# A change to a kernel

A Trainium2 kernel in Tile for eight cores. Each change is traced through the code before it is run; then its result is given, and at the end why.

## The inputs

From the reference program:

~~~python
kernel_name = 'mk_seq_preln_d1_jaxref_r8_0cb931'
~~~

The reference program's inputs, by name, type and shape, before any split over the cores:

~~~text
L0_attn_x: bfloat16 [4, 512, 128]
L0_attn_W_B: bfloat16 [128, 128]
L0_attn_b_B: bfloat16 [128]
L0_attn_W_C: bfloat16 [128, 128]
L0_attn_b_C: bfloat16 [128]
L0_attn_W_dt1: bfloat16 [128, 32]
L0_attn_b_dt1: bfloat16 [32]
L0_attn_W_dt2: bfloat16 [32, 128]
L0_attn_b_dt2: bfloat16 [128]
L0_attn_omega_base: bfloat16 [128]
L0_attn_D: bfloat16 [128]
L0_attn_W_out: bfloat16 [128, 128]
L0_attn_b_out: bfloat16 [128]
L0_ffn_Wr: bfloat16 [8, 128]
L0_ffn_W1: bfloat16 [8, 512, 128]
L0_ffn_W2: bfloat16 [8, 128, 512]
L0_ffn_W3: bfloat16 [8, 512, 128]
~~~

## The kernel

This version passes the check below.

~~~python
import math
import concourse.bass as bass
from concourse import mybir
from concourse.libnrt import PhysicalAddress, get_dma_mask_from_physical, logical_to_physical_core_id
ACT = mybir.ActivationFunctionType
ALU = mybir.AluOpType
AX = mybir.AxisListType
ET = mybir.EngineType
F32 = mybir.dt.float32
BF = mybir.dt.bfloat16
FH = mybir.dt.float16
I32 = mybir.dt.int32
GROUPS = [list(range(8))]
RANKS = ("core_a", "core_b", "hbm")
MAGIC = 12582912.0
NE = 8
CAP = 72
NS = 7 * CAP
def input_shard_spec():
    return {
        "L0_attn_x": (("core_a", "core_b"), None, None),
        "L0_ffn_W1": (RANKS, None, None),
        "L0_ffn_W2": (RANKS, None, None),
        "L0_ffn_W3": (RANKS, None, None),
    }
def kernel(tc, ins, outs):
    nc = tc.nc
    out = outs[0]
    P = 128
    def row(name):
        return ins[name][:].rearrange("(o n) -> o n", o=1)
    with tc.tile_pool(name="c", bufs=1) as cp, tc.tile_pool(name="w", bufs=4) as wp, \
            tc.tile_pool(name="ps", bufs=2, space=bass.MemoryType.PSUM) as pp, \
            tc.tile_pool(name="p1", bufs=1, space=bass.MemoryType.PSUM) as p1, \
            tc.manual_schedule(engines={ET.PE, ET.DVE, ET.Activation, ET.Pool, ET.SP}):
        def ps(tag, dt=F32):
            t = pp.tile([P, 512], F32, name="ps_" + tag, tag=tag)
            return t if dt == F32 else t[:].bitcast(dt)
        mm = nc.tensor.matmul
        def add(o, l, r):
            mm(o, l, r, start=False, stop=True, skip_group_check=True)
        def load(t, src):
            nc.sync.dma_start(out=t, in_=src)
        def col(name):
            return ins[name][:].rearrange("(n o) -> n o", o=1)
        xt = cp.tile([P, 2, 2, P], BF, name="xt")
        load(xt[:], ins["L0_attn_x"][0].rearrange("(c p t) d -> p c t d", c=2, p=P))
        wd1 = cp.tile([P, 32], BF, name="wd1")
        load(wd1[:], ins["L0_attn_W_dt1"][:, :])
        wz = cp.tile([P, 2, P], BF, name="wz")
        nc.vector.memset(wz[:], 0.0)
        bz = cp.tile([P, 1], BF, name="bz")
        nc.vector.memset(bz[:], 0.0)
        nc.vector.memset(bz[32:33, :], 1.0)
        load(wz[0:32, 0], ins["L0_attn_W_dt2"][:, :])
        load(bz[0:32, :], col("L0_attn_b_dt1"))
        load(wz[32:33, 0], row("L0_attn_b_dt2"))
        load(wz[32:33, 1], row("L0_attn_b_B"))
        w13 = cp.tile([P, 2, 4, P], BF, name="w13")
        load(w13[:, 0], ins["L0_ffn_W1"][0].rearrange("(p b) d -> p b d", p=P))
        wb = cp.tile([P, P], BF, name="wb")
        load(wb[:], ins["L0_attn_W_B"][:, :])
        rows = cp.tile([1, 3, P], BF, name="rows")
        load(rows[:, 0], row("L0_attn_omega_base"))
        load(w13[:, 1], ins["L0_ffn_W3"][0].rearrange("(p b) d -> p b d", p=P))
        wr = cp.tile([NE, P], BF, name="wr")
        load(wr[:], ins["L0_ffn_Wr"][:, :])
        dcol = cp.tile([P, 2], BF, name="dcol")
        load(dcol[:, 0:1], col("L0_attn_D"))
        wo = cp.tile([P, P], BF, name="wo")
        load(wo[:], ins["L0_attn_W_out"][:, :])
        wc = cp.tile([P, P], BF, name="wc")
        load(wc[:], ins["L0_attn_W_C"][:, :])
        load(rows[:, 1], row("L0_attn_b_C"))
        w2n = cp.tile([P, 512], BF, name="w2n")
        load(w2n[:], ins["L0_ffn_W2"][0])
        load(rows[:, 2], row("L0_attn_b_out"))
        load(dcol[:, 1:2], col("L0_attn_b_out"))
        scr = cp.tile([P, 2], F32, name="scr")
        hpi = cp.tile([P, 1], F32, name="hpi")
        nc.vector.memset(hpi[:], math.pi / 2)
        ncap = cp.tile([1, 1], F32, name="ncap")
        nc.vector.memset(ncap[:], -float(CAP))
        nc.scalar.activation(out=scr[:, 0:1], in_=hpi[:], func=ACT.Softplus)
        nhalf = cp.tile([P, 2], F32, name="nhalf")
        nc.vector.memset(nhalf[:], -0.5)
        zer = cp.tile([1, 512], BF, name="zer")
        nc.vector.memset(zer[:], 0.0)
        win = cp.tile([P, 2, P], FH, name="win")
        zero = cp.tile([P, 512], FH, name="zero")
        nc.vector.memset(zero[:], 0.0)
        onb = cp.tile([P, 256], BF, name="onb")
        nc.gpsimd.memset(onb[:], 1.0)
        onh = cp.tile([P, P], FH, name="onh")
        def diag(name, dt, one, n=P):
            t = cp.tile([P, P], dt, name=name)
            nc.gpsimd.affine_select(out=t[0:n, 0:n], in_=one[0:n, 0:n], pattern=[[-1, n]], base=0, channel_multiplier=1,
                                    compare_op=ALU.is_equal, fill=0.0)
            return t
        idb = diag("idb", BF, onb)
        nc.gpsimd.memset(onh[:], 1.0)
        idh = diag("idh", FH, onh)
        def ramp(j, base):
            nc.gpsimd.affine_select(out=win[:, j], in_=onh[:], pattern=[[1, P]], base=base, channel_multiplier=-1,
                                    compare_op=ALU.is_ge, fill=0.0)
        strict, tri = win[:, 0], win[:, 1]
        ramp(0, -1)
        ramp(1, 0)
        def rsqrt(v, name):
            ve = cp.tile([P, 2], F32, name=name + "e")
            nc.vector.tensor_scalar(out=ve[:], in0=v, scalar1=1e-5, scalar2=None, op0=ALU.add)
            y = cp.tile([P, 2], F32, name=name)
            nc.gpsimd.tensor_tensor(out=y[:], in0=ve[:], in1=nhalf[:], op=ALU.pow)
            return y
        idle = p1.tile([P, 512], F32, name="idle")
        def busy(n, w=128, first=False, at=None):
            for _ in range(n):
                mm((idle if at is None else at)[:, 256:256 + w], onb[:, 0:P], onb[:, 0:1].to_broadcast([P, w]), start=first, stop=True, skip_group_check=True)
        busy(1, 256, True)
        pid = nc.partition_id(engines=[ET.DVE, ET.PE])
        half = pid % 2
        def own(a, j):
            return a[:, j].rearrange("p t f -> p (t f)")[:, bass.ds(half * P, P)]
        w13T = cp.tile([P, 2, 512], BF, name="w13T")
        w2T = cp.tile([P, 512], BF, name="w2T")
        wall13 = cp.tile([P, NE, 2, 512], BF, name="wall13")
        wall2 = cp.tile([P, NE, 512], BF, name="wall2")
        def wtrans(j):
            pt = ps("t", BF) if j != 1 else p1.tile([P, 512], F32, name="w3t", tag="m")[:].bitcast(BF)
            for b in range(4):
                src = w13[:, j, b] if j < 2 else w2n[:].rearrange("d (f b) -> d b f", b=4)[:, b]
                nc.tensor.transpose(pt[:, b * P:(b + 1) * P], src, idb[:])
            return pt[:, 0:512]
        busy(4, 256)
        busy(1)
        pv = ps("h", BF)
        nc.tensor.transpose(pv[0:32, 0:P], wd1[:], idb[:])
        wd1T = cp.tile([32, P], BF, name="wd1T")
        nc.scalar.copy(out=wd1T[:], in_=pv[0:32, 0:P])
        busy(2, 256)
        pw = ps("h")
        mm(pw[:, 0:P], wd1T[:], wz[0:32, 0], start=True, stop=True)
        w12 = cp.tile([P, P], FH, name="w12")
        nc.scalar.copy(out=w12[:], in_=pw[:, 0:P])
        busy(2, 256)
        busy(1)
        mv = cp.tile([P, 4, 2], F32, name="mv")
        xn = cp.tile([P, 2, 2, P], FH, name="xn")
        xnT = cp.tile([P, 2, 2, P], FH, name="xnT")
        st = cp.tile([P, 4, 6], F32, name="st")
        rstd = []
        for c in range(2):
            for k in (2 * c, 2 * c + 1):
                nc.vector.bn_stats(out=st[:, k], in_=xt[:, c, k % 2])
            for k in (2 * c, 2 * c + 1):
                nc.vector.bn_aggr(out=mv[:, k], in_=st[:, k])
            rstd.append(rsqrt(mv[:, 2 * c:2 * c + 2, 1], f"r{c}"))
        cc_ = tc.collective(replica_groups=GROUPS, shared_outs=[wall13[:], wall2[:]], sems=3)
        cc = cc_.__enter__()
        sw = cc.sems
        iot = cp.tile([P, NS], FH, name="iot")
        nc.gpsimd.iota(iot[:], pattern=[[1, NS]], base=1, channel_multiplier=0, allow_small_or_imprecise_dtypes=True)
        sid = cp.tile([P, 7], F32, name="sid")
        nc.gpsimd.iota(sid[:], pattern=[[-CAP, 7]], base=6 * CAP + 1, channel_multiplier=1, allow_small_or_imprecise_dtypes=True)
        brow = cp.tile([1, 7], FH, name="brow")
        nc.gpsimd.iota(brow[:], pattern=[[-CAP, 7]], base=6 * CAP + 1, channel_multiplier=0, allow_small_or_imprecise_dtypes=True)
        zbs = []
        pts = []
        for c in range(2):
            zb = ps("z")
            zbs.append(zb)
            mm(zb[:].rearrange("p (k t s) -> p k t s", k=2, t=2), bz[:].to_broadcast([P, P]),
               wz[:].unsqueeze(2).to_broadcast([P, 2, 2, P]), start=True, stop=True)
            if c:
                pom = ps("h")
                mm(pom[:, 0:P], onb[0:1, 0:P], rows[:, 0], start=True, stop=True)
            pt = ps("t", FH)
            for t in range(2):
                k = 2 * c + t
                nc.vector.tensor_scalar(out=xn[:, c, t], in0=xt[:, c, t], scalar1=mv[:, k, 0:1], scalar2=rstd[c][:, t:t + 1],
                                        op0=ALU.subtract, op1=ALU.mult)
                nc.tensor.transpose(pt[:, t * P:(t + 1) * P], xn[:, c, t], idh[:])
            nc.scalar.copy(out=xnT[:, c].rearrange("p t f -> p (t f)"), in_=pt[:, 0:256])
        omc = cp.tile([P, P], FH, name="omc")
        nc.vector.tensor_scalar(out=omc[:], in0=pom[:, 0:P], scalar1=1.0 / (2 * math.pi), scalar2=None, op0=ALU.mult)
        wst = cp.tile([NE, 6], F32, name="wst")
        nc.vector.bn_stats(out=wst[:], in_=wr[:])
        wmv = cp.tile([NE, 2], F32, name="wmv")
        nc.vector.bn_aggr(out=wmv[:], in_=wst[:])
        wrc = cp.tile([NE, P], FH, name="wrc")
        nc.vector.tensor_scalar(out=wrc[:], in0=wr[:], scalar1=wmv[:, 0:1], scalar2=None, op0=ALU.subtract)
        cs = cp.tile([P, 2, 2, 2, P], FH, name="cs")
        prd = cp.tile([P, 2, 2, 2, P], FH, name="prd")
        dw = cp.tile([P, 2, 2, P], FH, name="dw")
        con = cp.tile([P, 2, 2, P], FH, name="con")
        dt = cp.tile([P, 2, 2, P], FH, name="dt")
        kk = cp.tile([P, 2, 256], F32, name="kk")
        rr = cp.tile([P, 2, 2, P], F32, name="rr")
        ra = cp.tile([P, 2, 2, P], F32, name="ra")
        for c in range(2):
            zb = zbs[c]
            for t in range(2):
                add(zb[:, t * P:(t + 1) * P], xnT[:, c, t], w12[:])
            for t in range(2):
                add(zb[:, (2 + t) * P:(3 + t) * P], xnT[:, c, t], wb[:])
            nc.scalar.activation(out=dt[:, c].rearrange("p t s -> p (t s)"), in_=zb[:, 0:256], func=ACT.Softplus)
            if c == 0:
                nc.vector.tensor_copy(out=w13T[:, 0], in_=wtrans(0))
        pt3 = wtrans(1)
        nc.scalar.activation(out=scr[:, 1:2], in_=dt[:, 1, 0, 0:1], func=ACT.Silu)
        diagD = cp.tile([P, P], BF, name="diagD")
        nc.gpsimd.tensor_tensor(out=diagD[:], in0=idb[:], in1=dcol[:, 0:1].to_broadcast([P, P]), op=ALU.mult)
        xnTf = xnT[:].rearrange("p c t f -> p (c t f)")
        xtf = xt[:].rearrange("p c t f -> p (c t f)")
        phs = []
        def phase(c):
            ph = ps("h")
            phs.append(ph)
            phv = ph[:, 0:256].rearrange("p (t s) -> p t s", t=2)
            if c:
                for t in range(2):
                    mm(phv, onh[:], dw[:, 0, t].unsqueeze(1).to_broadcast([P, 2, P]), start=t == 0, stop=True, skip_group_check=True)
            mm(phv, tri, dw[:, c, 0].unsqueeze(1).to_broadcast([P, 2, P]), start=c == 0, stop=True, skip_group_check=True)
            add(ph[:, 0:P], strict, dw[:, c, 1])
            add(ph[:, P:256], tri, dw[:, c, 1])
        def content(c, eng):
            eng.tensor_tensor(out=con[:, c].rearrange("p t s -> p (t s)"), in0=zbs[c][:, 256:512], in1=xn[:, c].rearrange("p t s -> p (t s)"), op=ALU.mult)
        def rnd(c):
            nc.vector.tensor_scalar(out=kk[:, c], in0=phs[c][:, 0:256], scalar1=MAGIC, scalar2=MAGIC, op0=ALU.add, op1=ALU.subtract)
        def rem(c):
            nc.vector.tensor_tensor(out=rr[:, c].rearrange("p t s -> p (t s)"), in0=phs[c][:, 0:256], in1=kk[:, c], op=ALU.subtract)
        def mag(c):
            nc.vector.tensor_scalar(out=ra[:, c].bitcast(I32), in0=rr[:, c].bitcast(I32), scalar1=0x7FFFFFFF, scalar2=None, op0=ALU.bitwise_and)
        for c in range(2):
            nc.vector.tensor_tensor(out=dw[:, c], in0=dt[:, c], in1=omc[:].unsqueeze(1).to_broadcast([P, 2, P]), op=ALU.mult)
            phase(c)
            if c == 0:
                content(0, nc.vector)
        pp1 = ps("t", BF)
        nc.tensor.transpose(pp1[:, 0:P], wo[:], idb[:])
        for j in range(2):
            nc.tensor.transpose(pp1[:, (j + 1) * P:(j + 2) * P], own(xt, j), idb[:])
        pcT = ps("t")
        mm(pcT[:, 0:256], rows[:, 1], onb[0:1, 0:256], start=True, stop=True)
        for j in range(2):
            add(pcT[:, j * P:(j + 1) * P], wc[:], own(xnT, j))
        pys = [idle]
        def py_prep(j):
            pv = pys[j][:, 0:P]
            mm(pys[j][:], onh[:], zero[:], start=True, stop=True)
            add(pv, onb[0:1, 0:P], rows[:, 2])
            add(pv, idb[:], own(xt, j))
            add(pv, own(xnT, j), diagD[:])
        py_prep(0)
        rnd(0)
        gate = cp.tile([P, 1], F32, name="gate")
        nc.gpsimd.tensor_copy(out=gate[:], in_=kk[:, 0, 0:1])
        inc = [cc.remote_dma_broadcast_einops(wall13[:, :, 0], w13T[:, 0], remote_sem=sw[0], repeat="R p f -> S p R f")]
        rem(0)
        rnd(1)
        mag(0)
        rem(1)
        mag(1)
        for c in range(2):
            nc.scalar.activation(out=cs[:, c, :, 1], in_=rr[:, c], func=ACT.Sin, scale=6.283185)
            nc.scalar.activation(out=cs[:, c, :, 0], in_=ra[:, c], func=ACT.Sin, scale=-6.283185, bias=hpi[:])
        nc.scalar.copy(out=w13T[:, 1], in_=pt3)
        inc.append(cc.remote_dma_broadcast_einops(wall13[:, :, 1], w13T[:, 1], remote_sem=sw[1], repeat="R p f -> S p R f"))
        pmem = [ps("z"), ps("z")]
        pys.append(p1.tile([P, 512], F32, name="py1", tag="m"))
        acc0, accr = idle[:, 256:512], pys[1][:, 256:512]
        pp2 = ps("h", FH)
        nc.tensor.transpose(pp2[:, 0:NE], wrc[:], idh[0:NE, 0:NE])
        wrT = cp.tile([P, 3, NE], FH, name="wrT")
        nc.scalar.copy(out=wrT[:, 0], in_=pp2[:, 0:NE])
        wxT = cp.tile([P, 3, P], BF, name="wxT")
        nc.scalar.copy(out=wxT[:].rearrange("p k f -> p (k f)"), in_=pp1[:, 0:384])
        CT = cp.tile([P, 256], F32, name="CT")
        nc.scalar.copy(out=CT[:], in_=pcT[:, 0:256])
        busy(1, 128, True, pmem[0])
        busy(11, at=pmem[0])
        wsel = win[:].rearrange("p b m -> p (b m)")[:, bass.ds(half * P, P)]
        def products(c):
            for t in range(2):
                nc.vector.tensor_tensor(out=prd[:, c, t], in0=cs[:, c, t], in1=con[:, c, t].unsqueeze(1).to_broadcast([P, 2, P]), op=ALU.mult)
        def gain(j, w, c, t):
            mm(pmem[j][:, 0:256], w, prd[:, c, t].rearrange("p k s -> p (k s)"), start=(c, t) == (0, 0), stop=(c, t) == (j, 1))
        products(0)
        content(1, nc.vector)
        gain(0, tri, 0, 0)
        gain(0, wsel, 0, 1)
        gain(1, onh[:], 0, 0)
        gain(1, onh[:], 0, 1)
        products(1)
        py_prep(1)
        pp3 = ps("h")
        mm(pp3[:, 0:NE], wxT[:, 0], wrT[:, 0], start=True, stop=True)
        gain(1, tri, 1, 0)
        gain(1, wsel, 1, 1)
        u = cp.tile([P, 2, 2, P], BF, name="u")
        retT = cp.tile([P, 2, P], BF, name="retT")
        prT = []
        def weigh(j):
            nc.vector.tensor_tensor(out=u[:, j].rearrange("p k s -> p (k s)"), in0=pmem[j][:, 0:256],
                                    in1=cs[:, j].rearrange("p t k s -> p (t k s)")[:, bass.ds(half * 256, 256)], op=ALU.mult)
        def turn(j):
            prT.append(ps("t"))
            mm(prT[j][:, 0:P], u[:, j, 0], idb[:], start=True, stop=False)
            mm(prT[j][:, 0:P], u[:, j, 1], idb[:], start=False, stop=True)
        weigh(0)
        nc.vector.tensor_tensor(out=wrT[:, 1], in0=wrT[:, 0], in1=dcol[:, 0:1].to_broadcast([P, NE]), op=ALU.mult)
        weigh(1)
        turn(0)
        nc.scalar.copy(out=wrT[:, 2], in_=pp3[:, 0:NE])
        pl = ps("z")
        mm(pl[:, 0:16].rearrange("p (t e) -> p t e", t=2), dcol[:, 1:2].to_broadcast([P, P]), wrT[:, 0].unsqueeze(1).to_broadcast([P, 2, NE]), start=True, stop=True)
        for j in range(2):
            add(pl[:, j * NE:(j + 1) * NE], wxT[:, 1 + j], wrT[:, 0])
            add(pl[:, j * NE:(j + 1) * NE], own(xnT, j), wrT[:, 1])
        turn(1)
        dum = ps("z")
        busy(1, 256, True, dum)
        st2 = cp.tile([P, 2, 6], F32, name="st2")
        mv2 = cp.tile([P, 2, 2], F32, name="mv2")
        for j in range(2):
            nc.vector.tensor_tensor(out=retT[:, j], in0=prT[j][:, 0:P], in1=CT[:, j * P:(j + 1) * P], op=ALU.mult)
            add(pl[:, j * NE:(j + 1) * NE], retT[:, j], wrT[:, 2])
            add(pys[j][:, 0:P], retT[:, j], wo[:])
        nc.scalar.copy(out=w2T[:], in_=wtrans(2))
        inc.append(cc.remote_dma_broadcast_einops(wall2[:], w2T[:], remote_sem=sw[2], repeat="R p f -> S p R f"))
        for k in range(2):
            cc.wait_inc(sw[k], inc[k], acquire=[wall13[:, :, k]])
        cc.wait_inc(sw[2], inc[2], acquire=[wall2[:]])
        cc_.__exit__(None, None, None)
        busy(4, 256, at=dum)
        plv = pl[:, 0:16].rearrange("p (t e) -> p t e", t=2)
        nc.vector.bn_stats(out=st2[:, 0], in_=pys[0][:, 0:P])
        mo = cp.tile([P, 2], F32, name="mo")
        nc.vector.tensor_reduce(out=mo[:], in_=plv[:, :, 1:NE], op=ALU.max, axis=AX.X)
        nc.vector.bn_stats(out=st2[:, 1], in_=pys[1][:, 0:P])
        msk = cp.tile([P, 2, 7], FH, name="msk")
        nc.vector.tensor_tensor(out=msk[:], in0=plv[:, :, 1:NE], in1=mo[:].unsqueeze(2).to_broadcast([P, 2, 7]), op=ALU.is_equal)
        pk = ps("h")
        pkv = pk[:, 0:14].rearrange("p (t e) -> p t e", t=2)
        mm(pkv, onh[0:1, :], brow[:].unsqueeze(1).to_broadcast([1, 2, 7]), start=True, stop=True)
        for (a, t, s) in ((strict, 0, 0), (onh[:], 1, 0), (strict, 1, 1)):
            add(pkv[:, t], a, msk[:, s])
        pn = ps("t")
        for t in range(2):
            mm(pn[0:1, 0:7], onh[:, 0:1], msk[:, t], start=t == 0, stop=t == 1)
        over = cp.tile([1, 7], F32, name="over")
        flg = cp.tile([1, 1], F32, name="flg")
        nc.scalar.activation(out=over[:], in_=pn[0:1, 0:7], func=ACT.Relu, bias=ncap[:], accum_out=flg[:])
        for j in range(2):
            nc.vector.bn_aggr(out=mv2[:, j], in_=st2[:, j])
        yr = rsqrt(mv2[:, :, 1], "r2")
        sp = cp.tile([P, 2, 7], F32, name="sp")
        nc.vector.tensor_tensor(out=sp[:], in0=pkv, in1=msk[:], op=ALU.mult)
        ma = cp.tile([P, 2], F32, name="ma")
        nc.vector.tensor_tensor(out=ma[:], in0=plv[:, :, 0], in1=mo[:], op=ALU.max)
        pos = cp.tile([P, 2], F32, name="pos")
        nc.vector.tensor_reduce(out=pos[:], in_=sp[:], op=ALU.max, axis=AX.X)
        xn2 = cp.tile([P, 2, P], FH, name="xn2")
        xn2T = cp.tile([P, 256], FH, name="xn2T")
        pm = cp.tile([P, 2, NS], FH, name="pm")
        def onehot(t):
            nc.vector.tensor_scalar(out=pm[:, t], in0=iot[:], scalar1=pos[:, t:t + 1], scalar2=None, op0=ALU.is_equal)
        onehot(0)
        pt = ps("t", FH)
        px = ps("t")
        busy(4, 256, at=dum)
        spill = nc.values_load(flg[:].bitcast(I32), engines=[ET.PE, ET.Activation, ET.Pool])
        busy(1, 256, at=dum)
        nb = cp.tile([P, 1], F32, name="nb")
        nc.vector.scalar_tensor_tensor(out=nb[:], in0=mv2[:, 1, 0:1], scalar=-1.0, in1=yr[:, 1:2], op0=ALU.mult, op1=ALU.mult)
        nc.vector.tensor_scalar(out=xn2[:, 0], in0=pys[0][:, 0:P], scalar1=mv2[:, 0, 0:1], scalar2=yr[:, 0:1], op0=ALU.subtract, op1=ALU.mult)
        nc.scalar.activation(out=xn2[:, 1], in_=pys[1][:, 0:P], func=ACT.Identity, scale=yr[:, 1:2], bias=nb[:])
        def every_token():
            nc.gpsimd.memset(sid[:], -1.0)
            pt2 = ps("h", FH)
            for t in range(2):
                nc.tensor.transpose(pt2[:, t * P:(t + 1) * P], xn2[:, t], idh[:])
            xe = cp.tile([P, 256], FH, name="xe")
            nc.scalar.copy(out=xe[:], in_=pt2[:, 0:256])
            left = cp.tile([P, 2], F32, name="left")
            nc.gpsimd.memset(left[:], 1.0)
            for e in range(1, 8):
                me = wp.tile([P, 2], F32, name="me")
                nc.gpsimd.tensor_tensor(out=me[:], in0=left[:], in1=msk[:, :, e - 1], op=ALU.mult)
                nc.gpsimd.tensor_tensor(out=left[:], in0=left[:], in1=me[:], op=ALU.subtract)
                hs = []
                for qq in range(2):
                    pa, p3 = ps("h"), ps("h")
                    for pz, m in ((pa, 0), (p3, 1)):
                        for j in range(2):
                            b = (2 * qq + j) * P
                            mm(pz[:, j * 256:(j + 1) * 256], wall13[:, e, m, b:b + P], xe[:], start=True, stop=True)
                    da = wp.tile([P, 512], BF, name="da")
                    nc.scalar.activation(out=da[:], in_=pa[:], func=ACT.Silu)
                    db = wp.tile([P, 512], F32, name="db")
                    nc.scalar.copy(out=db[:], in_=p3[:])
                    dh = wp.tile([P, 512], BF, name="dh")
                    nc.gpsimd.tensor_tensor(out=dh[:], in0=da[:], in1=db[:], op=ALU.mult)
                    hs.append(dh)
                for t in range(2):
                    po = ps("h")
                    for b in range(4):
                        mm(po[:, 0:P], hs[b // 2][:, (b % 2) * 256 + t * P:(b % 2) * 256 + (t + 1) * P], wall2[:, e, b * P:(b + 1) * P],
                           start=b == 0, stop=b == 3)
                    do = wp.tile([P, P], BF, name="do")
                    nc.scalar.activation(out=do[:], in_=po[:, 0:P], func=ACT.Identity, scale=me[:, t:t + 1])
                    add(accr[:, t * P:(t + 1) * P], idb[:], do[:])
        with tc.If(spill != 0):
            every_token()
        onehot(1)
        dp = cp.tile([P, 2, P], FH, name="dp")
        for t in range(2):
            nc.vector.tensor_scalar(out=dp[:, t], in0=idh[:], scalar1=pos[:, t:t + 1], scalar2=None, op0=ALU.mult)
        for t in range(2):
            nc.tensor.transpose(pt[:, t * P:(t + 1) * P], xn2[:, t], idh[:])
        nc.scalar.copy(out=xn2T[:], in_=pt[:, 0:256])
        x1 = cp.tile([P, 2, P], F32, name="x1")
        for t in range(2):
            nc.scalar.copy(out=x1[:, t], in_=pys[t][:, 0:P])
        for t in range(2):
            mm(px[:, 0:NS], xn2[:, t], pm[:, t], start=t == 0, stop=t == 1)
        lsh = cp.tile([P, 2, NE], F32, name="lsh")
        nc.vector.tensor_tensor(out=lsh[:], in0=plv, in1=ma[:].unsqueeze(2).to_broadcast([P, 2, NE]), op=ALU.subtract)
        lsc = cp.tile([P, 2, NE], F32, name="lsc")
        nc.vector.tensor_tensor(out=lsc[:], in0=lsh[:], in1=yr[:].unsqueeze(2).to_broadcast([P, 2, NE]), op=ALU.mult)
        th = cp.tile([P, 2, NE], F32, name="th")
        xs = cp.tile([P, 7, CAP], FH, name="xs")
        xsf = xs[:].rearrange("p e c -> p (e c)")
        pmT = cp.tile([P, 7, 256], FH, name="pmT")
        F4 = 4 * CAP
        hq = {}
        obs = {}
        def up0(qq):
            pa, p3 = ps("z"), ps("h")
            for pz, m in ((pa, 0), (p3, 1)):
                for j in range(2):
                    b = (2 * qq + j) * P
                    mm(pz[:, j * 256:(j + 1) * 256], wall13[:, 0, m, b:b + P], xn2T[:], start=True, stop=True)
            sl_ = wp.tile([P, 512], BF, name="sl_")
            nc.scalar.activation(out=sl_[:], in_=pa[:], func=ACT.Silu)
            hh = wp.tile([P, 512], BF, name="hh")
            nc.vector.tensor_tensor(out=hh[:], in0=p3[:], in1=sl_[:], op=ALU.mult)
            hq["0%d" % qq] = hh
        def down0(qq):
            hh = hq["0%d" % qq]
            for j in range(2):
                b = (2 * qq + j) * P
                for t in range(2):
                    add(acc0[:, t * P:(t + 1) * P], hh[:, j * 256 + t * P: j * 256 + (t + 1) * P], wall2[:, 0, b:b + P])
        def up(e):
            pa, p3 = ps("z"), ps("h")
            for pz, m in ((pa, 0), (p3, 1)):
                for b in range(4):
                    mm(pz[:, b * CAP:(b + 1) * CAP], wall13[:, e, m, b * P:(b + 1) * P], xs[:, 7 - e], start=True, stop=True)
            sl_ = wp.tile([P, 512], BF, name="sl_")
            nc.scalar.activation(out=sl_[:, 0:F4], in_=pa[:, 0:F4], func=ACT.Silu)
            hh = wp.tile([P, 512], BF, name="hh")
            nc.vector.tensor_tensor(out=hh[:, 0:F4], in0=p3[:, 0:F4], in1=sl_[:, 0:F4], op=ALU.mult)
            hq[e] = hh
        def down(e):
            hh = hq[e]
            po = ps("t")
            for b in range(4):
                mm(po[0:CAP, 0:P], hh[:, b * CAP:(b + 1) * CAP], wall2[:, e, b * P:(b + 1) * P], start=b == 0, stop=b == 3)
            ob = wp.tile([P, P], BF, name="ob")
            nc.scalar.copy(out=ob[0:CAP, :], in_=po[0:CAP, 0:P])
            obs[e] = ob
        def back(e):
            for t in range(2):
                add(accr[:, t * P:(t + 1) * P], pmT[0:CAP, e - 1, t * P:(t + 1) * P], obs[e][0:CAP, :])
        def slots(e, eng=nc.vector):
            eng.tensor_scalar(out=pmT[:, e - 1], in0=pbs[:], scalar1=sid[:, e - 1:e], scalar2=None, op0=ALU.is_equal)
        pb = ps("t")
        for t in range(2):
            mm(pb[:, t * P:(t + 1) * P], onh[:], dp[:, t], start=True, stop=True)
        pbs = cp.tile([P, 256], FH, name="pbs")
        nc.vector.tensor_copy(out=pbs[:], in_=pb[:, 0:256])
        H = 4 * CAP
        nc.scalar.copy(out=xsf[:, NS - H:NS], in_=px[:, NS - H:NS])
        nc.scalar.activation(out=th[:], in_=lsc[:], func=ACT.Tanh, scale=0.5)
        every = cp.tile([P, 4, 2, 2, P], BF, name="every")
        cf_ = tc.collective(replica_groups=GROUPS, shared_outs=[every[:]], sems=2)
        cf = cf_.__enter__()
        recv = cf.sems
        for e in (4, 5, 6, 7):
            slots(e, nc.gpsimd)
        for e in (1,):
            slots(e)
        tp = cp.tile([P, 2, NE], F32, name="tp")
        nc.vector.tensor_scalar(out=tp[:], in0=th[:], scalar1=1.0, scalar2=None, op0=ALU.add)
        tm = cp.tile([P, 2, NE], F32, name="tm")
        nc.vector.tensor_scalar(out=tm[:], in0=th[:], scalar1=-1.0, scalar2=1.0, op0=ALU.mult, op1=ALU.add)
        slots(2)
        tr = cp.tile([P, 2, NE], F32, name="tr")
        nc.vector.reciprocal(out=tr[:], in_=tm[:])
        ex = cp.tile([P, 2, NE], F32, name="ex")
        nc.vector.tensor_tensor(out=ex[:], in0=tp[:], in1=tr[:], op=ALU.mult)
        up0(0)
        up0(1)
        nc.scalar.copy(out=xsf[:, 0:NS - H], in_=px[:, 0:NS - H])
        es = cp.tile([P, 2], F32, name="es")
        nc.vector.tensor_reduce(out=es[:], in_=ex[:], op=ALU.add, axis=AX.X)
        em = cp.tile([P, 2], F32, name="em")
        nc.vector.tensor_reduce(out=em[:], in_=ex[:, :, 1:NE], op=ALU.max, axis=AX.X)
        slots(3)
        den = cp.tile([P, 2], F32, name="den")
        nc.vector.tensor_tensor(out=den[:], in0=em[:], in1=ex[:, :, 0], op=ALU.add)
        den2 = cp.tile([P, 2], F32, name="den2")
        rden = cp.tile([P, 2], F32, name="rden")
        g0 = cp.tile([P, 2], F32, name="g0")
        g1 = cp.tile([P, 2], F32, name="g1")
        y = cp.tile([P, 2, P], F32, name="y")
        for e in range(1, 8):
            up(e)
            if e == 1:
                down0(0)
            elif e == 2:
                down0(1)
            else:
                down(e - 2)
            if e > 4:
                back(e - 4)
            if e == 1:
                nc.vector.scalar_tensor_tensor(out=den2[:], in0=es[:], scalar=1e-9, in1=den[:], op0=ALU.mult, op1=ALU.max)
            if e == 2:
                nc.vector.reciprocal(out=rden[:], in_=den2[:])
            if e == 3:
                nc.vector.tensor_tensor(out=g0[:], in0=ex[:, :, 0], in1=rden[:], op=ALU.mult)
                nc.vector.tensor_tensor(out=g1[:], in0=em[:], in1=rden[:], op=ALU.mult)
            if e in (4, 5):
                t = e - 4
                nc.vector.scalar_tensor_tensor(out=y[:, t], in0=acc0[:, t * P:(t + 1) * P], scalar=g0[:, t:t + 1], in1=x1[:, t], op0=ALU.mult, op1=ALU.add)
        down(6)
        back(4)
        back(5)
        down(7)
        back(6)
        back(7)
        yo = every[:, 0, :, 0]
        for t in range(2):
            nc.vector.scalar_tensor_tensor(out=yo[:, t], in0=accr[:, t * P:(t + 1) * P], scalar=g1[:, t:t + 1], in1=y[:, t], op0=ALU.mult, op1=ALU.add)
        outv = out[:, :, :].rearrange("b (c p t) d -> p b c (t d)", c=2, p=P)
        def place(arm, r):
            return PhysicalAddress.from_phys(logical_to_physical_core_id(arm.logical - arm.logical % 8 + r, arm.node_id_4), node_id=arm.node_id_4)
        def mask(a, b):
            return get_dma_mask_from_physical(a.phys, b.phys)
        for arm in tc.SwitchCoreId([ET.Pool, ET.SP]):
            dst = place(arm, 0)
            r = arm.logical % 8
            if r:
                for j in range(2):
                    cf.remote_dma(every[:, r // 2, j, r % 2], yo[:, j], remote_sem=recv[r // 4], pid=dst.pnc, routing_id=dst.rid,
                                  dma_engine_mask=mask(arm.pa, dst))
            else:
                cf.wait_entry_barrier(synchronizes=[])
                for k in range(2):
                    part = every[:, 2 * k:2 * k + 2]
                    cf.wait_inc(recv[k], sum(2 * mask(place(arm, q), dst).bit_count() for q in range(4 * k, 4 * k + 4) if q), acquire=[part])
                    nc.sync.dma_start(out=outv[:, 2 * k:2 * k + 2], in_=part.rearrange("p b c t d -> p b c (t d)"))
        cf_.__exit__(None, None, None)
~~~

## The check

Each version is built for the chip and then run in the instruction-level simulator with its race detector on. The run must end, and the outputs must be finite and agree with the reference within bounds. A version can fail by a data race, a semaphore race, a deadlock, NaN or inf, wrong values, a read of memory that it has not written, or a refusal by the build. The simulator fills memory that was never written with NaN and refuses most reads of bytes that still belong to an earlier tile. Tile gives a tile its slot at its first write; tiles of one tag take their slots in the order in which the code first writes them, while other ready work may be reordered; a deadlock over slots is found when the kernel is built.

## Change 1, to the kernel above

~~~diff
--- before.py
+++ after.py
@@ -126,7 +126,7 @@
         wall13 = cp.tile([P, NE, 2, 512], BF, name="wall13")
         wall2 = cp.tile([P, NE, 512], BF, name="wall2")
         def wtrans(j):
-            pt = ps("t", BF) if j != 1 else p1.tile([P, 512], F32, name="w3t", tag="m")[:].bitcast(BF)
+            pt = ps("t", BF) if j == 0 else p1.tile([P, 512], F32, name="wt", tag="m")[:].bitcast(BF)
             for b in range(4):
                 src = w13[:, j, b] if j < 2 else w2n[:].rearrange("d (f b) -> d b f", b=4)[:, b]
                 nc.tensor.transpose(pt[:, b * P:(b + 1) * P], src, idb[:])
@@ -267,9 +267,8 @@
         nc.scalar.copy(out=w13T[:, 1], in_=pt3)
         inc.append(cc.remote_dma_broadcast_einops(wall13[:, :, 1], w13T[:, 1], remote_sem=sw[1], repeat="R p f -> S p R f"))
         pmem = [ps("z"), ps("z")]
-        pys.append(p1.tile([P, 512], F32, name="py1", tag="m"))
-        acc0, accr = idle[:, 256:512], pys[1][:, 256:512]
         pp2 = ps("h", FH)
+        pys.append(ps("h"))
         nc.tensor.transpose(pp2[:, 0:NE], wrc[:], idh[0:NE, 0:NE])
         wrT = cp.tile([P, 3, NE], FH, name="wrT")
         nc.scalar.copy(out=wrT[:, 0], in_=pp2[:, 0:NE])
@@ -277,8 +276,9 @@
         nc.scalar.copy(out=wxT[:].rearrange("p k f -> p (k f)"), in_=pp1[:, 0:384])
         CT = cp.tile([P, 256], F32, name="CT")
         nc.scalar.copy(out=CT[:], in_=pcT[:, 0:256])
+        py_prep(1)
         busy(1, 128, True, pmem[0])
-        busy(11, at=pmem[0])
+        busy(2, at=pmem[0])
         wsel = win[:].rearrange("p b m -> p (b m)")[:, bass.ds(half * P, P)]
         def products(c):
             for t in range(2):
@@ -292,9 +292,6 @@
         gain(1, onh[:], 0, 0)
         gain(1, onh[:], 0, 1)
         products(1)
-        py_prep(1)
-        pp3 = ps("h")
-        mm(pp3[:, 0:NE], wxT[:, 0], wrT[:, 0], start=True, stop=True)
         gain(1, tri, 1, 0)
         gain(1, wsel, 1, 1)
         u = cp.tile([P, 2, 2, P], BF, name="u")
@@ -311,13 +308,24 @@
         nc.vector.tensor_tensor(out=wrT[:, 1], in0=wrT[:, 0], in1=dcol[:, 0:1].to_broadcast([P, NE]), op=ALU.mult)
         weigh(1)
         turn(0)
+        pp3 = ps("h")
+        mm(pp3[:, 0:NE], wxT[:, 0], wrT[:, 0], start=True, stop=True)
         nc.scalar.copy(out=wrT[:, 2], in_=pp3[:, 0:NE])
         pl = ps("z")
         mm(pl[:, 0:16].rearrange("p (t e) -> p t e", t=2), dcol[:, 1:2].to_broadcast([P, P]), wrT[:, 0].unsqueeze(1).to_broadcast([P, 2, NE]), start=True, stop=True)
         for j in range(2):
             add(pl[:, j * NE:(j + 1) * NE], wxT[:, 1 + j], wrT[:, 0])
             add(pl[:, j * NE:(j + 1) * NE], own(xnT, j), wrT[:, 1])
+        pt4 = wtrans(2)
         turn(1)
+        nc.scalar.copy(out=w2T[:], in_=pt4)
+        inc.append(cc.remote_dma_broadcast_einops(wall2[:], w2T[:], remote_sem=sw[2], repeat="R p f -> S p R f"))
+        for k in range(2):
+            cc.wait_inc(sw[k], inc[k], acquire=[wall13[:, :, k]])
+        cc.wait_inc(sw[2], inc[2], acquire=[wall2[:]])
+        cc_.__exit__(None, None, None)
+        acc = p1.tile([P, 512], F32, name="acc", tag="m")
+        acc0, accr = acc[:, 0:256], acc[:, 256:512]
         dum = ps("z")
         busy(1, 256, True, dum)
         st2 = cp.tile([P, 2, 6], F32, name="st2")
@@ -326,13 +334,8 @@
             nc.vector.tensor_tensor(out=retT[:, j], in0=prT[j][:, 0:P], in1=CT[:, j * P:(j + 1) * P], op=ALU.mult)
             add(pl[:, j * NE:(j + 1) * NE], retT[:, j], wrT[:, 2])
             add(pys[j][:, 0:P], retT[:, j], wo[:])
-        nc.scalar.copy(out=w2T[:], in_=wtrans(2))
-        inc.append(cc.remote_dma_broadcast_einops(wall2[:], w2T[:], remote_sem=sw[2], repeat="R p f -> S p R f"))
-        for k in range(2):
-            cc.wait_inc(sw[k], inc[k], acquire=[wall13[:, :, k]])
-        cc.wait_inc(sw[2], inc[2], acquire=[wall2[:]])
-        cc_.__exit__(None, None, None)
-        busy(4, 256, at=dum)
+        mm(acc[:], onh[:], zero[:], start=True, stop=True)
+        busy(3, 256, at=dum)
         plv = pl[:, 0:16].rearrange("p (t e) -> p t e", t=2)
         nc.vector.bn_stats(out=st2[:, 0], in_=pys[0][:, 0:P])
         mo = cp.tile([P, 2], F32, name="mo")
@@ -377,7 +380,8 @@
         nc.scalar.activation(out=xn2[:, 1], in_=pys[1][:, 0:P], func=ACT.Identity, scale=yr[:, 1:2], bias=nb[:])
         def every_token():
             nc.gpsimd.memset(sid[:], -1.0)
-            pt2 = ps("h", FH)
+            pa, p3 = ps("z"), ps("h")
+            pt2 = p3[:].bitcast(FH)
             for t in range(2):
                 nc.tensor.transpose(pt2[:, t * P:(t + 1) * P], xn2[:, t], idh[:])
             xe = cp.tile([P, 256], FH, name="xe")
@@ -390,7 +394,6 @@
                 nc.gpsimd.tensor_tensor(out=left[:], in0=left[:], in1=me[:], op=ALU.subtract)
                 hs = []
                 for qq in range(2):
-                    pa, p3 = ps("h"), ps("h")
                     for pz, m in ((pa, 0), (p3, 1)):
                         for j in range(2):
                             b = (2 * qq + j) * P
@@ -403,12 +406,11 @@
                     nc.gpsimd.tensor_tensor(out=dh[:], in0=da[:], in1=db[:], op=ALU.mult)
                     hs.append(dh)
                 for t in range(2):
-                    po = ps("h")
                     for b in range(4):
-                        mm(po[:, 0:P], hs[b // 2][:, (b % 2) * 256 + t * P:(b % 2) * 256 + (t + 1) * P], wall2[:, e, b * P:(b + 1) * P],
+                        mm(pa[:, 0:P], hs[b // 2][:, (b % 2) * 256 + t * P:(b % 2) * 256 + (t + 1) * P], wall2[:, e, b * P:(b + 1) * P],
                            start=b == 0, stop=b == 3)
                     do = wp.tile([P, P], BF, name="do")
-                    nc.scalar.activation(out=do[:], in_=po[:, 0:P], func=ACT.Identity, scale=me[:, t:t + 1])
+                    nc.scalar.activation(out=do[:], in_=pa[:, 0:P], func=ACT.Identity, scale=me[:, t:t + 1])
                     add(accr[:, t * P:(t + 1) * P], idb[:], do[:])
         with tc.If(spill != 0):
             every_token()
@@ -435,23 +437,18 @@
         F4 = 4 * CAP
         hq = {}
         obs = {}
-        def up0(qq):
+        def up0(b):
             pa, p3 = ps("z"), ps("h")
             for pz, m in ((pa, 0), (p3, 1)):
-                for j in range(2):
-                    b = (2 * qq + j) * P
-                    mm(pz[:, j * 256:(j + 1) * 256], wall13[:, 0, m, b:b + P], xn2T[:], start=True, stop=True)
+                mm(pz[:, 0:256], wall13[:, 0, m, b * P:(b + 1) * P], xn2T[:], start=True, stop=True)
             sl_ = wp.tile([P, 512], BF, name="sl_")
-            nc.scalar.activation(out=sl_[:], in_=pa[:], func=ACT.Silu)
+            nc.scalar.activation(out=sl_[:, 0:256], in_=pa[:, 0:256], func=ACT.Silu)
             hh = wp.tile([P, 512], BF, name="hh")
-            nc.vector.tensor_tensor(out=hh[:], in0=p3[:], in1=sl_[:], op=ALU.mult)
-            hq["0%d" % qq] = hh
-        def down0(qq):
-            hh = hq["0%d" % qq]
-            for j in range(2):
-                b = (2 * qq + j) * P
-                for t in range(2):
-                    add(acc0[:, t * P:(t + 1) * P], hh[:, j * 256 + t * P: j * 256 + (t + 1) * P], wall2[:, 0, b:b + P])
+            nc.vector.tensor_tensor(out=hh[:, 0:256], in0=p3[:, 0:256], in1=sl_[:, 0:256], op=ALU.mult)
+            hq["0%d" % b] = hh
+        def down0(b):
+            for t in range(2):
+                add(acc0[:, t * P:(t + 1) * P], hq["0%d" % b][:, t * P:(t + 1) * P], wall2[:, 0, b * P:(b + 1) * P])
         def up(e):
             pa, p3 = ps("z"), ps("h")
             for pz, m in ((pa, 0), (p3, 1)):
@@ -487,54 +484,52 @@
         cf_ = tc.collective(replica_groups=GROUPS, shared_outs=[every[:]], sems=2)
         cf = cf_.__enter__()
         recv = cf.sems
-        for e in (4, 5, 6, 7):
+        for e in (3, 4, 5, 6, 7):
             slots(e, nc.gpsimd)
-        for e in (1,):
-            slots(e)
         tp = cp.tile([P, 2, NE], F32, name="tp")
-        nc.vector.tensor_scalar(out=tp[:], in0=th[:], scalar1=1.0, scalar2=None, op0=ALU.add)
         tm = cp.tile([P, 2, NE], F32, name="tm")
-        nc.vector.tensor_scalar(out=tm[:], in0=th[:], scalar1=-1.0, scalar2=1.0, op0=ALU.mult, op1=ALU.add)
-        slots(2)
         tr = cp.tile([P, 2, NE], F32, name="tr")
-        nc.vector.reciprocal(out=tr[:], in_=tm[:])
         ex = cp.tile([P, 2, NE], F32, name="ex")
-        nc.vector.tensor_tensor(out=ex[:], in0=tp[:], in1=tr[:], op=ALU.mult)
-        up0(0)
-        up0(1)
-        nc.scalar.copy(out=xsf[:, 0:NS - H], in_=px[:, 0:NS - H])
-        es = cp.tile([P, 2], F32, name="es")
-        nc.vector.tensor_reduce(out=es[:], in_=ex[:], op=ALU.add, axis=AX.X)
-        em = cp.tile([P, 2], F32, name="em")
-        nc.vector.tensor_reduce(out=em[:], in_=ex[:, :, 1:NE], op=ALU.max, axis=AX.X)
-        slots(3)
-        den = cp.tile([P, 2], F32, name="den")
-        nc.vector.tensor_tensor(out=den[:], in0=em[:], in1=ex[:, :, 0], op=ALU.add)
-        den2 = cp.tile([P, 2], F32, name="den2")
-        rden = cp.tile([P, 2], F32, name="rden")
-        g0 = cp.tile([P, 2], F32, name="g0")
-        g1 = cp.tile([P, 2], F32, name="g1")
+        es, em, den, den2, rden, g0, g1 = (cp.tile([P, 2], F32, name=n) for n in ("es", "em", "den", "den2", "rden", "g0", "g1"))
+        v = nc.vector
+        v.tensor_scalar(out=tp[:], in0=th[:], scalar1=1.0, scalar2=None, op0=ALU.add)
+        v.tensor_scalar(out=tm[:], in0=th[:], scalar1=-1.0, scalar2=1.0, op0=ALU.mult, op1=ALU.add)
+        gates = [
+            lambda: v.reciprocal(out=tr[:], in_=tm[:]),
+            lambda: slots(1),
+            lambda: v.tensor_tensor(out=ex[:], in0=tp[:], in1=tr[:], op=ALU.mult),
+            lambda: slots(2),
+            lambda: (v.tensor_reduce(out=es[:], in_=ex[:], op=ALU.add, axis=AX.X),
+                     v.tensor_reduce(out=em[:], in_=ex[:, :, 1:NE], op=ALU.max, axis=AX.X)),
+            lambda: v.tensor_tensor(out=den[:], in0=em[:], in1=ex[:, :, 0], op=ALU.add),
+            lambda: v.scalar_tensor_tensor(out=den2[:], in0=es[:], scalar=1e-9, in1=den[:], op0=ALU.mult, op1=ALU.max),
+            lambda: v.reciprocal(out=rden[:], in_=den2[:]),
+            lambda: (v.tensor_tensor(out=g0[:], in0=ex[:, :, 0], in1=rden[:], op=ALU.mult),
+                     v.tensor_tensor(out=g1[:], in0=em[:], in1=rden[:], op=ALU.mult)),
+        ]
+        ys = cp.tile([P, 2, P], F32, name="ys")
         y = cp.tile([P, 2, P], F32, name="y")
-        for e in range(1, 8):
-            up(e)
-            if e == 1:
-                down0(0)
-            elif e == 2:
-                down0(1)
-            else:
-                down(e - 2)
-            if e > 4:
-                back(e - 4)
-            if e == 1:
-                nc.vector.scalar_tensor_tensor(out=den2[:], in0=es[:], scalar=1e-9, in1=den[:], op0=ALU.mult, op1=ALU.max)
-            if e == 2:
-                nc.vector.reciprocal(out=rden[:], in_=den2[:])
-            if e == 3:
-                nc.vector.tensor_tensor(out=g0[:], in0=ex[:, :, 0], in1=rden[:], op=ALU.mult)
-                nc.vector.tensor_tensor(out=g1[:], in0=em[:], in1=rden[:], op=ALU.mult)
-            if e in (4, 5):
-                t = e - 4
-                nc.vector.scalar_tensor_tensor(out=y[:, t], in0=acc0[:, t * P:(t + 1) * P], scalar=g0[:, t:t + 1], in1=x1[:, t], op0=ALU.mult, op1=ALU.add)
+        def first():
+            for t in range(2):
+                nc.scalar.activation(out=ys[:, t], in_=acc0[:, t * P:(t + 1) * P], func=ACT.Identity, scale=g0[:, t:t + 1])
+            nc.gpsimd.tensor_tensor(out=y[:], in0=ys[:], in1=x1[:], op=ALU.add)
+        ups = [(up0, 0), (up0, 1), (up, 1), (up0, 2), (up, 2), (up0, 3), (up, 3), (up, 4), (up, 5), (up, 6), (up, 7)]
+        seen = []
+        for k, (f, a) in enumerate(ups):
+            f(a)
+            if gates:
+                gates.pop(0)()
+            if k == 1:
+                nc.scalar.copy(out=xsf[:, 0:NS - H], in_=px[:, 0:NS - H])
+            if k > 1:
+                f, a = ups[k - 2]
+                (down0 if f == up0 else down)(a)
+                if f == up:
+                    seen.append(a)
+                    if len(seen) > 2:
+                        back(seen[-3])
+            if k == 8:
+                first()
         down(6)
         back(4)
         back(5)
~~~

### Trace

1. Hunks in order.
 - `wtrans`: only j=0 uses tag "t"; j=1 and j=2 use `p1` tag "m".
 - `pys[1]` moves from tag "m" to tag "h", called after `pp2`; the old `acc0`/`accr` definitions go.
 - `py_prep(1)` moves before the busy matmuls on `pmem[0]`, and 11 become 2.
 - `pp3` moves after `turn(0)`.
 - `wtrans(2)`, its copy, its broadcast, the three waits and `cc_.__exit__` move before `dum`. `acc` is a new tile of tag "m" holding `acc0` and `accr`, zeroed by a matmul.
 - `every_token`: one `pa` (z) and one `p3` (h), with `pt2` a bitcast of `p3` and `po` replaced by `pa`.
 - `up0`/`down0` run per 128-row block, four times each.
 - Gates become a list of lambdas; slots(3) goes to Pool; `first()` uses ScalarE and Pool; the schedule is the 11-entry `ups`.

2. PSUM space. `pp` has tags z, t, h at two banks each, six in all. `p1` has `idle` and "m", two. The total stays at 8 banks and no new tag is added.

3. Tag "m": wt(j=1), wt(j=2), acc in one slot. The first is last read by `nc.scalar.copy(out=w13T[:, 1], in_=pt3)`, ahead on ScalarE of everything that needs `wtrans(2)`. The second is last read by `nc.scalar.copy(out=w2T[:], in_=pt4)`. On ScalarE that directly follows the `wrT[:, 2]` copy, which waits for `pp3`, itself after `turn(0)` on TensorE. `acc` is first written by `mm(acc[:], onh[:], zero[:], ...)`, later on TensorE than all of these. No edge points back.

4. Tag "h": first writes run pv, pw, pom, ph0, ph1, pp2, py1, pp3, pk, (p3 in the If), up p3s. Can `py1`, alive until the `x1` copies, starve `pk`? pp2 needs ph0 freed by `rem(0)`; py1 needs ph1 freed by `rem(1)`. Both are earlier DVE work that waits on nothing later. pp3 then takes the slot pp2 leaves after the `wrT[:, 0]` copy. pk takes pp3's after the `wrT[:, 2]` copy. In the If, `p3` takes pk's after `sp` is computed on DVE. That holds if a slot is taken from the free ones. Were slots fixed in strict rotation, pk would fall on py1's slot and TensorE would wait for a copy behind it. Tile's scheduler allocates from a free pool at first write, so one free slot suffices.

5. Tag "z": zb0, zb1, pmem0, pmem1, pl, dum, then `pa`. pl needs weigh(0) and dum needs weigh(1), both before. In the If, pl still lives, since `lsh` reads `plv` afterwards. dum's last write is `busy(1, 256, at=dum)` before the If, so `pa` gets dum's slot. After the If, up0(0) and up0(1) have one slot at once and the other after `lsh`, which is earlier in DVE order than the first `hh`. No cycle.

6. Tag "t", from `turn(0)` on: prT0, prT1, pn, pt, px, pb, po. The first po is at k=4, after `px` is released by the copy at k=1. All producers precede.

7. Is py1 correct in its new place? `py_prep(1)` zeroes all 512 columns with start=True and then adds bias, x and the `diagD` term. `own(xnT, 1)` and `diagD` are already used by earlier work. `retT` and `wo` are added later into columns 0:128. Nothing else starts a group in that bank while py1 lives, so no bits are cleared.

8. `acc`: the start=True matmul covers the whole bank with zeros and sets its bits. The Trainium skill (PSUM) says a `first_mm` clears the bits of a whole bank, so a later start there would make the next `add` overwrite its sum. `down0`, `back` and the spill path all use `add`, start=False. The zeroing precedes the If, so spilled sums survive. acc0 and accr are disjoint columns.

9. `every_token`: `xe` reads `pt2` before any matmul writes p3, as those matmuls take `xe` as operand. `pa` is read by the Silu into `da`, `p3` by the copy into `db`; the next qq overwrites after these reads through same-tile tracking. Down for t=0 writes `pa[:, 0:P]`, `do` reads it, t=1 overwrites. `hs` holds SBUF tiles, so values are kept.

10. Collective: each wait follows its broadcast, `inc[2]` being appended just before. `w2T` depends on `w2n` and `idb` only. `wall13` and `wall2` reads stay after the waits. Which queue runs `wait_inc` is not printed, but nothing now behind the waits is needed by any of the three sends on the printed lines: w13T[:,0], w13T[:,1] and w2T are all produced earlier.

11. Schedule `ups`: k=0 up0(0), pop reciprocal. k=1 up0(1), slots(1), and the low half of `xsf`. k=2 up(1), `ex`, down0(0). k=4 up(2), es/em, down(1). k=7 up(4), `rden`, down0(3). k=8 up(5), g0/g1, down(3), `back(1)`, `first()`. k=9 up(6), down(4), back(2). k=10 up(7), down(5), back(3). Nine gates meet nine pops. Then down(6), back(4), back(5), down(7), back(6), back(7). Every expert is counted once, and acc0 has all four blocks before `first()`.

12. Does up(5) read unwritten `xs`? xs[:, 2] is columns 144:216, in 0:216, written at k=1. up(1) to up(4) read 216:504, copied earlier. `hh` and `sl_` use four buffers with at most three live. `ob`: three wait at most, and a fourth is written at down before the oldest's back; four fit. At the tail, 4, 5, 6 live, then 4 and 5 go before 7. slots(1) and slots(2) at k=1, 3 precede back(1) and back(2); slots(3) on Pool reads SBUF `pbs`, `sid`.

13. Legality of `first()`: ScalarE reads PSUM acc0 with a [P,1] scale into fp32 SBUF; Pool adds `ys` and `x1`, both SBUF. The skill's bar on GpSimd in PSUM is respected. Could ScalarE's read of acc0 collide with `back` on accr in the same bank? The skill (PSUM) calls that a collision even on disjoint columns. Both are one tile, and Tile serialises two engines in one bank of one tensor. `back(1)` sits before `first()`, `back(2)` after; each gets an edge, none circular.

14. The generator builds seven tiles with `name=n`. Would they share one slot? `diag` builds `idb` and `idh` through one variable `t` in a bufs=1 pool, both live for long, so the name sets the tag. `g0` and its fellows stay distinct. `ys` adds 1 KiB per partition.

15. Weighing: arithmetic is unchanged: y = g0·acc0 + x1, then g1·accr. The riskiest new access is `pk` in tag "h" beside the long-lived `py1`; the `wrT[:, 2]` copy, which frees pp3's slot, closes it. The forecast is a pass, with a slot deadlock as the residual risk.

Verdict before the run: it passes the check (chance of passing: 80 in 100).

### Result

The version passed the check.

## Why change 1 passed

A near version deadlocked:

~~~text
concourse.bass_interp.DeadlockException: Deadlock detected!
Tile ps_h_444 (needed by I-442, BassTileConditionalBlock from kernel.py::416) is waiting for a slot of tag 'h' of pool 'ps' (bufs=2); only 1 of that tag's slots is held (by ps_h_322), but this control-flow block can't start until as many are free as its body uses.
If the tiles on a line above must be live at the same time, raise bufs= for their tag or give some of them another tag.
Core 0, ins I-756, InstMatmult from kernel.py::423 deadlocked waiting for instruction I-442, BassTileConditionalBlock from kernel.py::416 to start in instruction I-756
[cut]
~~~

From that version to this one:

~~~diff
--- before.py
+++ after.py
@@ -381,5 +381,6 @@
         def every_token():
             nc.gpsimd.memset(sid[:], -1.0)
-            pt2 = ps("h", FH)
+            pa, p3 = ps("z"), ps("h")
+            pt2 = p3[:].bitcast(FH)
             for t in range(2):
                 nc.tensor.transpose(pt2[:, t * P:(t + 1) * P], xn2[:, t], idh[:])
@@ -394,5 +395,4 @@
                 hs = []
                 for qq in range(2):
-                    pa, p3 = ps("h"), ps("h")
                     for pz, m in ((pa, 0), (p3, 1)):
                         for j in range(2):
@@ -407,10 +407,9 @@
                     hs.append(dh)
                 for t in range(2):
-                    po = ps("h")
                     for b in range(4):
-                        mm(po[:, 0:P], hs[b // 2][:, (b % 2) * 256 + t * P:(b % 2) * 256 + (t + 1) * P], wall2[:, e, b * P:(b + 1) * P],
+                        mm(pa[:, 0:P], hs[b // 2][:, (b % 2) * 256 + t * P:(b % 2) * 256 + (t + 1) * P], wall2[:, e, b * P:(b + 1) * P],
                            start=b == 0, stop=b == 3)
                     do = wp.tile([P, P], BF, name="do")
-                    nc.scalar.activation(out=do[:], in_=po[:, 0:P], func=ACT.Identity, scale=me[:, t:t + 1])
+                    nc.scalar.activation(out=do[:], in_=pa[:, 0:P], func=ACT.Identity, scale=me[:, t:t + 1])
                     add(accr[:, t * P:(t + 1) * P], idb[:], do[:])
         with tc.If(spill != 0):
~~~

The weak point is `with tc.If(spill != 0)`. The near version's message states the rule: the block "can't start until as many are free as its body uses", whether or not the tokens spill.

The change moves `pys[1]` into tag "h" with `pys.append(ps("h"))`. That tile lives past the block, because `nc.scalar.copy(out=x1[:, t], in_=pys[t][:, 0:P])` reads it afterwards, so one of the two "h" slots is held. The held ps_h_322 is likely this tile; the message prints only the id.

The near body takes `pa, p3 = ps("h"), ps("h")`, plus `pt2` and `po` in "h". It therefore needs both slots, one of which is freed only by work after the block.

Here the body takes `pa, p3 = ps("z"), ps("h")` once, bitcasts `pt2` from `p3` and reuses `pa` for the down product. That is one slot of each tag. In "h" the slot comes free when `sp` has read `pkv`. In "z", `pl` stays held for `lsh`, while `dum` ends with `busy(1, 256, at=dum)` before the block.

The kernel before the change could use "h" twice because `py1` then sat in `p1` tag "m", which left both "h" slots free for the block.

On a chip. No chip run of this version is shown, and a pass in the simulator leaves that open.

The trace in hindsight. The forecast was right. Steps 4 and 5 decided it: they count one "h" slot beside `py1` and one "z" slot beside `pl` for the If. They miss the block rule that the slots for all tiles its body first writes must be free at the start; step 4 leaned on free-pool allocation, and step 15 named `pk` rather than the block as the riskiest access.

Step 12 is false in "a fourth is written at down before the oldest's back": at k=8, 9, 10 and at `down(6)`, two `ob` tiles wait and the third is written, so three is the peak.

Step 10 left open "Which queue runs `wait_inc`"; by default it executes nothing and holds no engine. The pass settles the doubt on strict rotation in step 4 and on tile names in step 14, for this build.

To carry over. When a tile that outlives a Tile `If` moves into a tag the body also uses, count that tag's slots held across the block and check that the rest cover all the body needs at its start, even if the branch is not taken.
